# A change to a kernel

A Trainium2 kernel in Tile. Each change is traced through the code before it is run; then its result is given, and at the end why.

## The inputs

From the reference program:

~~~python
kernel_name = 'mk_gnn_resnorm_d1_gnn_r8_718a2d'
~~~

The reference program's inputs, by name, type and shape:

~~~text
x: float32 [6250, 64]
src: int32 [206250]
dst: int32 [206250]
edge_attr_64: float32 [206250, 64]
L0_gnn_Wq: float32 [3, 64, 64]
L0_gnn_bq: float32 [3, 64]
L0_gnn_Wk: float32 [3, 64, 64]
L0_gnn_bk: float32 [3, 64]
L0_gnn_Wv: float32 [3, 64, 64]
L0_gnn_bv: float32 [3, 64]
L0_gnn_We: float32 [3, 64, 64]
L0_gnn_Ws: float32 [3, 64, 64]
L0_gnn_bs: float32 [3, 64]
L0_gnn_ln_gamma: float32 [2, 64]
L0_gnn_ln_beta: float32 [2, 64]
~~~

## The kernel

This version passes the check below. Parts that the changes do not touch are left out, as marked.

~~~python
from contextlib import ExitStack
import concourse.bass as bass
import concourse.tile as tile
from concourse import mybir
from concourse.bass import ds
from concourse.masks import make_identity
from concourse._compat import with_exitstack
F32 = mybir.dt.float32
I32 = mybir.dt.int32
BF16 = mybir.dt.bfloat16
FP16 = mybir.dt.float16
F32R = mybir.dt.float32r
# ... lines 13 to 16 left out
P = 128
D = 64
L = 3
T = 4
CH = T * P
# ... lines 22 to 25 left out
W = 32
BITS = 5
FAR = 2.0**100
GS = 4
LB = 4
TC = 6
CE = TC * P
HT = TC // 2
# ... lines 34 to 68 left out
):
# ... lines 70 to 79 left out
    psum = ctx.enter_context(tc.tile_pool(name="psum", bufs=2, space=bass.MemoryType.PSUM))
    def ps(tag):
        return psum.tile([P, 512], F32, tag=tag, name=f"ps_{tag}")
# ... lines 83 to 100 left out
    pw = ps("a")
# ... lines 102 to 121 left out
    with tc.tile_pool(name="plan", bufs=1) as plan:
        NK = -(-NC // P)
        rows = plan.tile([P, NK, CH], I32, name="rows")
        first = plan.tile([P, NK], F32, name="first")
        last = plan.tile([P, NK], F32, name="last")
        nc.vector.memset(first, NONE)
        nc.vector.memset(last, -1.0)
        for k in range(NK):
            n = min(P, NC - k * P)
            nc.sync.dma_start(rows[:n, k, :], dst[k * P : k * P + n, :])
            nc.vector.tensor_reduce(first[:n, k : k + 1], rows[:n, k, :], AX.X, ALU.min)
            nc.vector.tensor_reduce(last[:n, k : k + 1], rows[:n, k, :], AX.X, ALU.max)
        nc.vector.tensor_scalar(first, first, -float(P), None, ALU.add)
# ... lines 135 to 142 left out
        p_lo, p_hi = ps("a"), ps("s")
        for k in range(NK):
            has = plan.tile([P, NB], F32, tag="has", bufs=2, name="has")
            nc.vector.tensor_scalar(has, base, first[:, k : k + 1], None, ALU.is_gt)
            nc.vector.scalar_tensor_tensor(has, base, last[:, k : k + 1], has, ALU.is_le, ALU.mult)
# ... lines 148 to 162 left out
        upto = plan.tile([NB, NB], F32, name="upto")
        nc.gpsimd.memset(upto, 1.0)
        nc.gpsimd.affine_select(
            out=upto, in_=upto, compare_op=ALU.is_ge, fill=0.0, base=0, pattern=[[1, NB]], channel_multiplier=-1
        )
        p_end, p_first = ps("p"), ps("g")
        nc.tensor.matmul(p_end[:, :NB], spread[:, 1, :], upto, start=True, stop=True)
# ... lines 170 to 218 left out
    for layer in range(L):
        table = dram.tile([NB * P, 2 * D], F32, name=f"table{layer}")
        with tc.tile_pool(name=f"node{layer}", bufs=2) as work:
            for g, n in groups:
                pt = ps("a")
# ... lines 224 to 227 left out
                pq = ps("s")
# ... lines 229 to 231 left out
                pe = ps("p")
# ... lines 233 to 235 left out
                for j in range(0, n, 2):
                    m = min(2, n - j)
                    pk = ps("g").rearrange("p (j c) -> p j c", j=2)
# ... lines 239 to 253 left out
        with tc.tile_pool(name=f"ahead{layer}", bufs=1) as ahead, tc.tile_pool(name=f"edge{layer}", bufs=2) as work:
            def load(pipe, iv):
                c = nc.values_load(
# ... lines 257 to 260 left out
                    skip_runtime_bounds_check_because="pairs of a block run from its first chunk to its last",
                )
                feat = pipe.intermediate_tile([P, T, 3 * D], F32, name="feat")
                to = pipe.intermediate_tile([P, CH], I32, name="to")
# ... lines 265 to 273 left out
                nc.sync.dma_start(to, dst[ds(c, 1), :].to_broadcast([P, CH]))
                nc.sync.dma_start(feat[:, :, 2 * D :], ea[ds(c, 1)].rearrange("o (t p) d -> p (o t) d", p=P))
                return feat, to, idx
            def attend(pipe, iv, loaded):
                feat, to, _ = loaded
                b = nc.values_load(
# ... lines 280 to 283 left out
                    skip_runtime_bounds_check_because="a count of blocks before the last",
# ... lines 285 to 288 left out
                nc.scalar.copy(q, qq[:, ds(b * P, P)])
                pt = ps("a")
# ... lines 291 to 293 left out
                nc.scalar.copy(featT, pt)
                p_s = ps("s")
                nc.tensor.matmul(p_s, q, featT, start=True, stop=True)
                score = work.tile([P, CH], F32, name="score")
                nc.vector.tensor_scalar(score, to, cur[:, 0:1], -BIG, ALU.not_equal, ALU.mult)
# ... lines 299 to 316 left out
                p_t = ps("p")
# ... lines 318 to 321 left out
                p_g = ps("g")
                for t in range(T):
                    vals = feat[:, t, :].rearrange("p (a d) -> p a d", d=D)[:, 0:3:2, :]
                    nc.tensor.matmul(
                        p_g[:, :P], probT[:, t * P : (t + 1) * P], vals, start=(t == 0), stop=(t == T - 1)
                    )
                nc.vector.scalar_tensor_tensor(
                    acc[:, ds(b * P, P)], acc[:, ds(b * P, P)], keep, p_g[:, :P], ALU.mult, ALU.add
# ... lines 330 to 333 left out
        with tc.tile_pool(name=f"post{layer}", bufs=2) as work:
# ... lines 335 to 337 left out
            for g, n in groups:
# ... lines 339 to 345 left out
                pt = ps("a")
# ... lines 347 to 349 left out
                nc.scalar.copy(wT[:, : n * P], pt[:, : n * P])
                po = ps("g")
# ... lines 352 to 364 left out
    with tc.tile_pool(name="end", bufs=1) as work:
# ... lines 366 to 403 left out
):
# ... lines 405 to 407 left out
    tiles = dst.shape[0] * T
    NT = (tiles - 1) // (LB * TC)
    REST = tiles - NT * LB * TC
    assert NT > LEAD[0] and REST <= TC
    NC = NT * LB + 1
    NK = -(-NC // P)
    R = P + 2
# ... lines 415 to 426 left out
    def size(k):
        return TC if k < NT else REST
# ... lines 429 to 432 left out
    feats = ctx.enter_context(tc.tile_pool(name="feats", bufs=FB))
    tos = ctx.enter_context(tc.tile_pool(name="tos", bufs=2))
    turns = ctx.enter_context(tc.tile_pool(name="turns", bufs=1))
    ahead = ctx.enter_context(tc.tile_pool(name="ahead", bufs=3))
    work = ctx.enter_context(tc.tile_pool(name="work", bufs=2))
# ... lines 438 to 441 left out
    sorts = early.enter_context(tc.tile_pool(name="sorts", bufs=2))
    psum = [early.enter_context(tc.tile_pool(name="psum0", bufs=1, space=bass.MemoryType.PSUM))]
    stock = [early.enter_context(tc.tile_pool(name="picks0", bufs=2))]
    bank_of = {"node": "g", "s0": "s", "s1": "s", "w0": "p", "w1": "p"}
    def ps(use):
        tag = bank_of.get(use, use)
        wide = 2 if len(psum) > 1 and tag == "x" else 1
        return psum[-1].tile(
            [P, wide * 512], F32, tag=tag, name=f"ps_{tag}", bufs={"a": 2, "x": 2}.get(tag, 1)
        )
# ... lines 452 to 456 left out
    def placed(layer, k):
        return k < NT and (layer > 0 or k >= U0)
    def picked(layer, k):
        if not placed(layer, k) or k < LEAD[layer]:
# ... lines 461 to 463 left out
    eaP = dram.tile([NT, P, LB * TC * D], F32, name="eaP")
# ... lines 465 to 468 left out
    HEAD = U0 * LB * TC
    src_a = const.tile([P, HEAD], I32, name="src_a")
    nc.sync.dma_start(src_a, src[:, :HEAD])
    src_b = const.tile([P, tiles], I32, name="src_b")
    loaded = {}
    filled = {}
    def fetch(layer, k):
        c0, m = batches[k]
        feat = feats.tile([P, LB * TC * 2 * D], F32, name="feat")
        if layer or placed(layer, k):
            half = feat[:, LB * TC * D :]
            if layer and placed(layer, k):
# ... lines 481 to 486 left out
        if not placed(layer, k):
# ... lines 488 to 501 left out
        feat = loaded[layer, k]
# ... lines 503 to 511 left out
    def indices(layer, k, c):
        i = (k * LB + c) * TC
# ... lines 514 to 521 left out
        pending.extend((layer, k, c) for c in range(batches[k][1]))
    def release(layer, upto, copy=nc.vector.tensor_copy):
        while pending and pending[0][0] == layer and pending[0][1] * LB + pending[0][2] < upto:
# ... lines 525 to 527 left out
            gate = gates.tile([P, TC], I32, name="gate")
            copy(gate[:, :n], index[:, i : i + n])
# ... lines 530 to 542 left out
    rows = [start[:, k * CE : (k + 1) * CE].bitcast(I32) for k in range(NK)]
    nc.vector.memset(rows[NK - 1], N)
    for k in range(NK):
# ... lines 546 to 548 left out
        nc.sync.dma_start(rows[k][:whole, :], dst[e0 : e0 + whole * CE].rearrange("(c e) -> c e", e=CE))
        if whole < n:
            e0 += whole * CE
            nc.sync.dma_start(
                rows[k][whole:n, : REST * P], dst[e0 : e0 + REST * P].rearrange("(c e) -> c e", e=REST * P)
# ... lines 554 to 580 left out
    places = dram.tile([NC, BITS + 1, CE], BF16, name="places")
# ... lines 582 to 586 left out
    tables = [dram.tile([(NB + 1) * P, R], F32, name=f"part{h}") for h in range(2)]
# ... lines 588 to 590 left out
    def locate(k, m):
        half = HE // 2
        for i in range(4):
# ... lines 594 to 596 left out
            bits = room[:, half : half + (BITS + 1) * half // 2].bitcast(BF16)
            bits = bits.rearrange("p (b e) -> p b e", b=BITS + 1)
            nc.vector.memset(bits[:m, BITS, :], 1.0)
            for b in reversed(range(BITS)):
                here = start[:, at] if b == BITS - 1 else place
# ... lines 602 to 608 left out
    bit = const.tile([P, BITS + 1], F32, name="bit")
    for b in (6, 5) + tuple(reversed(range(BITS))):
        h = bit[:, min(b, BITS) : min(b, BITS) + 1]
        nc.vector.tensor_scalar(h, own, 2.0**b, None, ALU.is_ge)
        nc.vector.scalar_tensor_tensor(own, h, -(2.0**b), own, ALU.mult, ALU.add)
    nc.vector.tensor_reduce(bit[:, BITS:], bit[:, :BITS], AX.X, ALU.add)
    nc.vector.tensor_scalar(bit[:, BITS:], bit[:, BITS:], -1.0, None, ALU.mult)
    nc.vector.tensor_scalar(bit[:, :BITS], bit[:, :BITS], 2.0, -1.0, ALU.mult, ALU.add)
    code = nodes.tile([P, GS * P], F32, name="qs", bufs=1)[:, : 2 * P]
    nc.vector.memset(code, 0.0)
    for j in range(LB):
        strip = slice(j * W, (j + 1) * W)
        for at in (j * (BITS + 1), P + j * W):
            nc.vector.tensor_copy(code[strip, at : at + BITS + 1], bit[strip, :])
    pc = ps("a")
    nc.tensor.transpose(pc[: LB * (BITS + 1), :P], code[:, : LB * (BITS + 1)], ident)
    nc.tensor.transpose(pc[:, P : 2 * P], code[:, P:], ident)
    codeT = const.tile([LB * (BITS + 1), P], BF16, name="codeT")
    nc.vector.tensor_scalar(codeT, pc[: LB * (BITS + 1), :P], FAR, None, ALU.mult)
# ... lines 628 to 633 left out
    for k in range(NK):
        n = min(P, NC - k * P)
        nc.vector.tensor_reduce(span[:n, k, 0:1], rows[k][:n, :], AX.X, ALU.min)
        nc.vector.tensor_reduce(span[:n, k, 1:2], rows[k][:n, :], AX.X, ALU.max)
# ... lines 638 to 644 left out
    def mask_out(k):
        n = min(P, NC - k * P)
        nc.vector.tensor_scalar(
            start[:n, k * CE : (k + 1) * CE], rows[k][:n], float(N), span[:n, k, 0:1], ALU.min, ALU.subtract
        )
    eq = const.tile([D, L, P], F32, name="eq")
    be = const.tile([P, L], F32, name="be")
    def widen(i):
        pw = ps("a")
# ... lines 654 to 674 left out
    def judge():
        for _ in range(3):
            yield
        first, last = ends[:, :, 0], ends[:, :, 1]
# ... lines 679 to 687 left out
        nc.vector.tensor_tensor(odd[:, 0, :], limit, first, ALU.is_gt)
# ... lines 689 to 694 left out
        nc.vector.tensor_tensor(odd[:, 1, :], first, limit, ALU.is_gt)
        nc.vector.tensor_tensor(odd[:, 0, :], odd[:, 0, :], odd[:, 1, :], ALU.max)
        yield
        nc.vector.scalar_tensor_tensor(odd[:, 1, :], last, -float(W), first, ALU.add, ALU.is_ge)
        nc.vector.tensor_tensor(odd[:, 0, :], odd[:, 0, :], odd[:, 1, :], ALU.max)
        yield
        nc.vector.scalar_tensor_tensor(
            odd[:, 1, : NC - 2], first[:, : NC - 2], float(W), first[:, 2:], ALU.add, ALU.is_gt
# ... lines 703 to 709 left out
    ROW_ONE, ROW_P, ROW_H, ROW_K = BITS, BITS + 1, BITS + 2, BITS + 3
# ... lines 711 to 719 left out
    odd = const.tile([P, GC * TC], BF16, name="odd")
    kbs = const.tile([P, NT, NP, LB], mybir.dt.uint8, name="kbs")
    four = const.tile([P, KB], F32, name="four")
    shift = const.tile([P, TC, 2], F32, name="shift")
    stamps = [const.tile([P, LB * TC, W], BF16, name=f"stamp{i}") for i in range(2)]
    def tools():
# ... lines 726 to 736 left out
        nc.vector.memset(odd.rearrange("p (c j s) -> p c j s", j=2, s=TC)[:, :, 1], 1.0)
# ... lines 738 to 744 left out
        at = [ident[:, i::W] for i in range(ROW_K + 1)]
# ... lines 746 to 757 left out
    def mark(g):
        c0 = g * GC
        m = min(GC, NT * LB - c0)
        n = m * TC
        H = 2 * m
        k, r0 = c0 // P, c0 % P
        S = src_b[:, c0 * TC : c0 * TC + n]
        misc = sorts.tile([P, ROWS, GC * TC], BF16, name="misc")[:, :, :n]
        pos = sorts.tile([P, GC * TC], F32, name="pos")[:, :n]
        room = sorts.tile([P, NW + 2, GC * TC], F32, name="spare", bufs=1)
# ... lines 768 to 772 left out
        flags = sorts.tile([P, 4, GC * TC], BF16, name="flags", bufs=1)
        adds = flags.rearrange("p r (i h) -> p r i h", i=HT)[:, :, :, :H]
        sofar = small.tile([1, NW, 2 * GC], F32, name="sofar", bufs=1)[:, :, :H]
        by = "p (h i) -> p h i"
# ... lines 777 to 790 left out
        total = ps("a")[0:1, : CELLS * H].rearrange("o (q h) -> o q h", q=CELLS)
# ... lines 792 to 809 left out
        for i in range(HT):
            before = ps("a")[:, : CELLS * H].rearrange("p (q h) -> p q h", q=CELLS)
# ... lines 812 to 834 left out
        pa = ps("a")
# ... lines 836 to 845 left out
        nc.scalar.copy(wide, el)
# ... lines 847 to 851 left out
        nc.scalar.copy(whole[0], S)
        nc.vector.copy_predicated(whole[0], wide.bitcast(I32), whole[1])
        nc.vector.tensor_scalar(whole[1], whole[0], P - 1, None, ALU.bitwise_and)
        nc.scalar.copy(misc[:, ROW_P - 1], whole[1])
# ... lines 856 to 859 left out
        nc.scalar.copy(misc[:, ROW_H - 1], other[0])
        nc.vector.tensor_scalar(other[1], whole[0], shift_by, KB - 1, ALU.logical_shift_right, ALU.bitwise_and)
        nc.scalar.copy(misc[:, ROW_K - 1], other[1])
        yield
        pn = ps("a")
        w0 = r0 // W * W
        wide = min(W, NC - k * P - w0)
        place = pn[:, : TC * wide].rearrange("p (t c) -> p c t", t=TC)[:, r0 - w0 : r0 - w0 + m]
        for t in range(TC):
# ... lines 869 to 874 left out
        nc.vector.tensor_copy(v.rearrange("p (c t) -> p c t", t=TC), place)
        for b in reversed(range(BITS)):
# ... lines 877 to 906 left out
    class Move:
# ... lines 908 to 913 left out
        def impress(self):
            misc, self.pos = marks[self.c0 // GC]
            self.at = (self.c0 % GC) * TC
            spots = slice(self.at, self.at + LB * TC)
            nc.scalar.copy(self.stamp[:, :, :BITS], misc[:, :BITS, spots].rearrange("p r c -> p c r"))
            nc.scalar.copy(
                self.stamp[:, :, ROW_P : ROW_K + 1], misc[:, BITS:, spots].rearrange("p r c -> p c r")
            )
        def row(self, h, i, t):
            for c in range(2 * i, 2 * i + 2):
                hit = sorts.tile([P, HE], BF16, name="hit", bufs=12)
                at = self.at + c * TC + h * HT + t
                nc.vector.tensor_scalar(hit, ruler, self.pos[:, at : at + 1], None, ALU.is_equal)
                self.hits[h, c, t] = hit
        def products(self, h, i, t):
            if not t:
                self.px = ps("x")
                if i:
                    self.pm = ps("m")
            for part in range(3):
                for j in range(2):
                    nc.tensor.matmul(
                        self.px[j * D : (j + 1) * D, :HE],
                        self.parts[2 * h + i].thirds[part][:, j, t * D : (t + 1) * D],
                        self.hits[h, 2 * i + j, t],
                        start=(t == 0 and part == 0),
                        stop=(t == HT - 1 and part == 2),
                    )
            if i:
                for c in range(LB):
                    nc.tensor.matmul(
                        self.pm[c * W : (c + 1) * W, :HE],
                        self.stamp[:, c * TC + h * HT + t, :],
# ... lines 947 to 952 left out
        def drain(self, h, i):
# ... lines 954 to 957 left out
            if i:
                if not h:
                    self.to = sorts.tile([P, CE], BF16, name="to", bufs=1)
                nc.scalar.copy(halves(self.to), spread(self.pm))
            if not h:
                self.eT[i] = sorts.tile([P, CE], F32, name="eT")
            nc.scalar.copy(halves(self.eT[i]), spread(self.px))
# ... lines 965 to 967 left out
        def across(self, i, h):
            pn = ps("a")
# ... lines 970 to 973 left out
            if placed(0, self.k):
                eN = filled[self.k][:, 2 * i * TC * D : 2 * (i + 1) * TC * D]
# ... lines 976 to 979 left out
            nc.scalar.copy(here, pn[:, :HE].rearrange("p (t j d) -> p t j d", j=2, d=D))
            kept = eaP[self.k, :, 2 * i * TC * D : 2 * (i + 1) * TC * D]
            if not placed(0, self.k):
# ... lines 983 to 988 left out
        def shade(self, h):
            if not h:
                self.mask = tos.tile([P, CE], BF16, name="mask", bufs=1)
            pm = ps("m")
            cols = slice(h * HE, (h + 1) * HE)
            nc.tensor.matmul(pm[:, :HE], codeW, self.to[:, cols], start=True, stop=True)
            nc.scalar.copy(self.mask[:, cols], pm[:, :HE])
            if h:
                nc.scalar.dma_start(maskS[self.k], self.mask)
        def index(self):
            k = self.k
            n = NP
            pi = ps("g")[:, : TC * 3 * LB].rearrange("p (t v c) -> p t v c", t=TC, v=3)
            pk = ps("a")[:LB, : n * P].rearrange("c (t h e) -> c t h e", t=n, h=2)
            those = self.to[:, : n * P].rearrange("p (t h e) -> p t h e", t=n, h=2)
            for h in range(2):
                nc.tensor.matmul(pk[:, :, h], keyc[:, h], those[:, :, h], start=True, stop=True)
            for t in range(TC):
                nc.tensor.matmul(
                    pi[:, t].rearrange("p v c -> p (v c)"),
                    self.to[:, t * P : (t + 1) * P],
# ... lines 1010 to 1013 left out
            mine = src_b[:, k * LB * TC : (k + 1) * LB * TC]
            nc.vector.tensor_tensor(
                mine.rearrange("p (c j t) -> p t c j", j=2, t=TC),
                pi[:, :, 0].rearrange("p t (c j) -> p t c j", j=2),
                shift.unsqueeze(2).to_broadcast([P, TC, LB // 2, 2]),
# ... lines 1019 to 1025 left out
            nc.scalar.copy(key.rearrange("c t e -> c (t e)"), pk.rearrange("c t h e -> c (t h e)"))
# ... lines 1027 to 1039 left out
    def sorter():
# ... lines 1041 to 1048 left out
        todo = [part for move in moves for part in move.parts]
        steps = [(part, t) for part in todo for t in range(HT)]
        for part in todo[:5]:
            part.load()
# ... lines 1053 to 1063 left out
        for n, move in enumerate(moves):
            if marked and (n + 2 >= len(moves) or moves[n + 2] is marked[0][1]):
                marking = mark(marked.pop(0)[0])
            for s in range(n * 4 * HT, (n + 1) * 4 * HT):
                part, t = steps[s]
                if part is move.parts[3] and not t and n + 1 < len(moves):
# ... lines 1070 to 1075 left out
                if n:
                    moves[n - 1].put(part.h, part.i, t)
                move.products(part.h, part.i, t)
# ... lines 1079 to 1085 left out
        for part in moves[-1].parts:
            for t in range(HT):
                moves[-1].put(part.h, part.i, t)
# ... lines 1089 to 1094 left out
    held = []
    lacking = []
    def split(w, y):
        at = w % HALF * WB
        here = parts[w // HALF][:, :, at : at + WB]
        nc.scalar.copy(here[:, 0], y)
# ... lines 1101 to 1123 left out
    class Picker:
        def __init__(self, layer):
# ... lines 1126 to 1129 left out
            self.free = list(range(self.room))
# ... lines 1131 to 1136 left out
        def aim(self):
            while self.free and self.todo and (self.layer, self.todo[0][0]) in self.ready:
# ... lines 1139 to 1150 left out
                at = self.free.pop(0)
                hot = stock[0].tile([P, NH, LB * P], F32R, name=f"hot{at}", bufs=1)[:, :, :n]
                first = t * LB * P
                for h in range(NH):
                    nc.vector.tensor_scalar(
                        hot[:, h], keys[self.layer, k][:, first : first + n], rank[:, h : h + 1], None, ALU.is_equal
                    )
                self.hots[k, t] = at, hot
        def swap(self, left=0):
            while len(self.swaps) > left:
# ... lines 1161 to 1163 left out
                nc.scalar.copy(spare, those[:, 0])
                nc.scalar.copy(those[:, 0], those[:, 1])
                nc.scalar.copy(those[:, 1], spare)
# ... lines 1167 to 1192 left out
        def batch(self, k):
            for pair, t0, m in self.picks(k):
# ... lines 1195 to 1198 left out
                px = ps(bank)[:, : m * 512].rearrange("p (t c b d) -> p t c b d", t=m, c=2, b=KB)
                for t in range(t0, t0 + m):
# ... lines 1201 to 1213 left out
                    if not any(t < more for more in self.plan[k][pair + 1 :]):
                        self.free.append(self.hots.pop((k, t))[0])
# ... lines 1216 to 1243 left out
    def project(layer, g, n, y):
        pt = ps("a")
# ... lines 1246 to 1250 left out
        pe = ps("a")
# ... lines 1252 to 1258 left out
        pk = ps("node")[:, : n * (D + 1)].rearrange("p (j c) -> p j c", j=n)
# ... lines 1260 to 1291 left out
    def finish(layer, g, n):
# ... lines 1293 to 1322 left out
        pt = ps("a")
# ... lines 1324 to 1326 left out
        nc.scalar.copy(wT[:, : n * P], pt[:, : n * P])
# ... lines 1328 to 1332 left out
        nc.vector.tensor_scalar(inv[:, :n], has, 1.0e-30, None, ALU.max)
        nc.vector.reciprocal(inv[:, :n], inv[:, :n])
        nc.vector.tensor_tensor(has, has, inv[:, :n], ALU.mult)
        vb = nodes.tile([P, GS, D], F32, name="vb", bufs=1)[:, :n]
        nc.vector.tensor_tensor(
            vb,
            bvb[:, layer : layer + 1, :].to_broadcast([P, n, D]),
            has.unsqueeze(2).to_broadcast([P, n, D]),
            ALU.mult,
        )
        nc.vector.tensor_tensor(vb, vb, sk[:, :, :D], ALU.add)
        yield
        po = ps("node")[:, : n * D].rearrange("p (j d) -> p j d", d=D)
        for j in range(n):
            nc.tensor.matmul(po[:, j, :], wT[:, j * P : (j + 1) * P], ve[:, layer, :], start=True, stop=True)
        y = nodes.tile([P, GS, D], F32, name="y")[:, :n]
        for j in range(n):
            nc.vector.scalar_tensor_tensor(
                y[:, j, :], po[:, j, :], inv[:, j : j + 1], vb[:, j, :], ALU.mult, ALU.add
            )
        nc.vector.tensor_scalar(y, y, 0.0, None, ALU.max)
        if layer < L - 1:
            yield from norm(y, n, layer, not at_end and g + 2 * GS > NB)
            if not at_end:
                yield
            nc.sync.dma_start(
                xts[layer + 1][g * P : (g + n) * P, :].rearrange("(j p) d -> p j d", p=P), y
            )
            written.add((layer, g))
            yield
            yield from project(layer + 1, g, n, y)
            return
        top = small.tile([P, GS], F32, name="high")[:, :n]
        nc.vector.tensor_reduce(top, y, AX.X, ALU.max)
        nc.vector.tensor_tensor(y, y, top.unsqueeze(2).to_broadcast([P, n, D]), ALU.subtract)
        ex = stock[0].tile([P, GS, D], F32, name="ex", bufs=1)[:, :n]
        nc.scalar.activation(ex, y, AF.Exp)
        if at_end:
            nc.scalar.preload_act_table(AF.Ln)
        nc.vector.tensor_tensor(y, y, xr, ALU.add)
        yield
        lse = small.tile([P, GS], F32, name="lse")
        nc.vector.tensor_reduce(lse[:, :n], ex, AX.X, ALU.add)
        nc.scalar.activation(lse[:, :n], lse[:, :n], AF.Ln)
        if at_end:
            nc.scalar.preload_act_table(AF.Sqrt)
        yield
        for j in range(n):
            nc.vector.tensor_scalar(y[:, j, :], y[:, j, :], lse[:, j : j + 1], None, ALU.subtract)
        yield from norm(y, n, None, not at_end and g + 2 * GS > NB)
        full = min(n, N // P - g)
        if full:
            nc.sync.dma_start(out[g * P : (g + full) * P, :].rearrange("(j p) d -> p j d", p=P), y[:, :full])
        if full < n:
            nc.sync.dma_start(out[(g + full) * P :, :], y[: N - (g + full) * P, full, :])
    active = []
    ending = []
    written = set()
    def advance(those=None):
        those = active if those is None else those
        for g in list(those):
            if next(g, those) is those:
                those.remove(g)
    class Unit:
        def __init__(self, layer, c, m):
            self.layer, self.c, self.m = layer, c, m
            self.rows = m * W
            self.k = c // LB
            self.tiles = size(self.k)
            self.cols = self.tiles * P
            self.halves = [slice(0, HE), slice(HE, self.cols)]
            self.q = ahead.tile([P, LB * W], F32, name="q")
            self.placed = placed(layer, self.k)
            self.plain = not layer and not self.placed
        def shade(self):
            if self.placed:
                self.mask = tos.tile([P, CE], BF16, name="shade")
                nc.sync.dma_start(self.mask, maskS[self.k])
        def cover(self):
            n = self.m * (BITS + 1)
# ... lines 1413 to 1418 stand in the diff
                nc.tensor.matmul(pc[: self.rows, :w], codeT[:n, : self.rows], to[:n, cols], start=True, stop=True)
                nc.scalar.copy(self.mask[: self.rows, cols], pc[: self.rows, :w])
        def ask(self):
            self.b = []
            for j in range(self.m):
                b = nc.values_load(
                    base[0:1, self.c + j : self.c + j + 1],
                    engines=(ENG.SP,),
                    min_val=0,
                    max_val=NB * P,
                    skip_runtime_bounds_check_because="the least of a chunk's nodes, NB*128 at most",
                )
                self.b.append(b)
                nc.sync.dma_start(self.q[:, j * W : (j + 1) * W], qq[self.layer][:, ds(b, W)])
        def feat(self, j):
            return loaded[self.layer, self.k][:, j]
        def across(self):
            self.featT = []
            if not self.placed:
                self.cover()
            for _ in range(self.m if self.layer else 1):
                self.more()
        def more(self):
            j = len(self.featT)
            if j == self.m:
                return
            if self.layer and j == LB - 1:
                self.featT.append(stock[0].tile([P, CE], F32, name="fourth", bufs=2))
            else:
                self.featT.append(work.tile([P, CE], F32, name="featT", bufs=6))
            if not self.plain:
                self.turned(j, True)
        def turned(self, j, back):
            kept = eaS[self.c + j, :, : self.cols]
            here = self.featT[j][D:, : self.cols]
            if back:
                nc.sync.dma_start(here, kept)
            else:
                nc.sync.dma_start(kept, here)
        def turn(self, j):
            self.more()
            if self.plain:
                for cols in self.halves:
                    pt = ps("a")
                    w = cols.stop - cols.start
                    for t in range(w // P):
                        rows = self.feat(j)[:, cols.start // P + t].rearrange("p h d -> p (h d)")
                        nc.tensor.transpose(pt[:, t * P : (t + 1) * P], rows, ident)
                    nc.scalar.copy(self.featT[j][:, cols], pt[:, :w])
                return
            pt = ps("a")
            n = self.tiles // 2
            assert 2 * n == self.tiles
            rows = self.feat(j)[:, :, 0].rearrange("p t d -> p (t d)")
            for t in range(n):
                nc.tensor.transpose(pt[:, t * P : (t + 1) * P], rows[:, 2 * t * D : 2 * (t + 1) * D], ident)
            featT = self.featT[j][:D, : self.cols].rearrange("d (i h e) -> d i h e", h=2, e=P)
            for h in range(2):
                nc.scalar.copy(
                    featT[:, :, h, :], pt[h * D : (h + 1) * D, : n * P].rearrange("d (i e) -> d i e", e=P)
                )
        def scores(self, h):
            n, cols = self.rows, self.halves[h]
            w = cols.stop - cols.start
            p_s = ps(f"s{h}")
            for j in range(self.m):
                rows = slice(j * W, (j + 1) * W)
                nc.tensor.matmul(p_s[rows, :w], self.q[:, rows], self.featT[j][:, cols], start=True, stop=True)
            self.scored = p_s
        def most(self, h):
            n, cols = self.rows, self.halves[h]
            w = cols.stop - cols.start
            p_s = self.scored
            if h and self.plain and self.k >= NT:
                self.turned(0, False)
            if not h:
                self.part = work.tile([P, R], F32, name="part", bufs=3)
                self.prob = work.tile([P, CE], F32, name="prob", bufs=1)
                self.top = small.tile([P, 2], F32, name="most")
            nc.vector.tensor_tensor_reduce(
                out=self.prob[:n, cols],
                in0=p_s[:n, :w],
                in1=self.mask[:n, cols],
                scale=1.0,
                scalar=self.top[:n, 0:1] if h else M_INIT,
                op0=ALU.add,
                op1=ALU.max,
                accum_out=self.top[:n, h : h + 1],
            )
            if not h:
                return
            neg = self.part[:n, P : P + 1]
            nc.vector.tensor_scalar(neg, self.top[:n, 1:2], -1.0, -M_INIT, ALU.mult, ALU.min)
            nc.scalar.activation(
                self.prob[:n, : self.cols],
                self.prob[:n, : self.cols],
                AF.Exp,
                bias=neg,
                accum_out=self.part[:n, P + 1 : P + 2],
            )
        def weights(self, h):
            n, cols = self.rows, self.halves[h]
            t0, m = h * HT, (cols.stop - cols.start) // P
            p_t = ps(f"w{h}")[:, : m * P].rearrange("p (t n) -> p t n", t=m)
            for t in range(m):
                at = (t0 + t) * P
                nc.tensor.transpose(p_t[:, t, :n], self.prob[:n, at : at + P], ident[:n, :n])
# ... lines 1526 to 1535 stand in the diff
                        p_g[rows, :].rearrange("n (h d) -> n h d", h=2),
                        self.probT[:, t, rows],
                        batch[:, j, t],
# ... lines 1539 to 1545 stand in the diff
                    continue
                nc.sync.dma_start(
                    tables[(self.c + j) % 2][ds(self.b[j], W), :], self.part[j * W : (j + 1) * W, :]
                )
    widen(0)
    first = begin(*groups[0])
    next(first)
    mask_out(0)
    rest = locate(0, U0 * LB)
    next(rest)
    release(0, LB + 1)
    next(first, None)
    next(rest)
    release(0, LB + 2)
    for _ in first:
        pass
    for _ in rest:
        pass
    release(0, LB + 3)
    nc.vector.tensor_copy(base, ends[:, :, 0])
    release(0, 2 * LB)
    active.append(begin(*groups[1]))
    active.append(divide())
    active.append(late())
    active.append(judge())
    advance()
    sorting = sorter()
    waiting = [begin(g, n) for g, n in groups[2:]]
    chunks = {}
    NU = len(units)
    def ask(layer, u):
        if u < NU:
            chunks[layer, u] = Unit(layer, *units[u])
            chunks[layer, u].ask()
    rooms = [(0, k) for k in range(2, FB)]
    def serve():
        while rooms:
            layer, k = rooms[0]
            if k < NU:
                if not (layer, k) in loaded:
                    fetch(layer, k)
                if not layer and placed(0, k) and k not in moved:
                    return
                await_turn(layer, k)
            elif layer + 1 < L and k - NU < FB:
                if not layer and k - NU not in crossed:
                    return
                fetch(layer + 1, k - NU)
            rooms.pop(0)
    def room(layer, k):
        rooms.append((layer, k))
        serve()
    def move(n):
        for _ in range(n):
            next(sorting, None)
            serve()
    keys = {}
    def decode(layer, k):
        n = picked(layer, k) if k < NT else 0
        if n and (layer, k) not in keys and (layer or k in moved):
            room = max(PICKS[layer]) * P
            keys[layer, k] = stock[0].tile([P, room], FP16, name="keys")
            nc.sync.dma_start(
                keys[layer, k][:, : n * P],
                keyS[k].rearrange("t c e -> (t c e)")[: n * P].partition_broadcast(P),
            )
    class Line:
# ... lines 1613 to 1625 stand in the diff
        def weights(self, u, h):
            if u >= 0:
                chunks[self.layer, u].weights(h)
        def products(self, u, h):
            if u >= 0:
                chunks[self.layer, u].scores(h)
        def most(self, u, h):
            if u >= 0:
                chunks[self.layer, u].most(h)
        def scores(self, u, h):
            self.products(u, h)
            self.most(u, h)
        def begun(self):
            for u in range(self.stored, self.summed):
                chunks[self.layer, u].store(0)
                self.halved = u
        def store(self):
            for u in range(self.stored, self.summed):
                chunks[self.layer, u].store(1 if self.halved == u else None)
                self.stored = u + 1
            ended = sum(units[self.stored - 1]) if self.stored else 0
            while self.todo and self.todo[0][0] <= ended:
                ending.append(finish(self.layer, *self.todo.pop(0)[1]))
    def step(n=1):
        for _ in range(n):
            advance()
    current = [0]
    def close_up(n=1):
        step(n)
        for _ in range(n):
            advance(ending)
        if lacking or held:
            reload(current[0] + 1)
    ask(0, 0)
    chunks[0, 0].across()
    chunks[0, 0].shade()
    serve()
    for layer in range(L):
        line = Line(layer)
        assert not picked(layer, 0)
        def free(u, j):
            lead = 2 * LB if not layer else min(2 * LB, LB + u)
            release(layer, u * LB + j + (0 if not layer else 1) + lead, nc.scalar.copy)
        picker = Picker(layer)
        for u in range(NU - 2):
            this = chunks[layer, u]
            picking = picker.batch(u + 1)
            n = len(picker.picks(u + 1))
# ... lines 1674 to 1680 stand in the diff
            for j in range(LB):
# ... lines 1682 to 1691 stand in the diff
                if j == 1:
                    line.begun()
                    if not layer and placed(0, u + 1):
                        line.most(u - 1, 1)
                a, b = -(-n * j // LB), -(-n * (j + 1) // LB)
                if layer:
# ... lines 1698 to 1704 stand in the diff
                    step()
                if not layer:
                    move(pace - pace // 2)
                    if j == 0:
                        line.most(u - 1, 0)
                    for _ in range(b - a):
                        next(picking, None)
                    move(pace // 2)
                    picker.evacuate()
                if j == 0:
                    if not layer:
                        line.products(u - 1, 1)
                        if not placed(0, u + 1):
                            line.most(u - 1, 1)
                    ask(layer, u + 1)
                    if not placed(layer, u + 1):
# ... lines 1721 to 1726 stand in the diff
                        chunks[layer, u + 1].shade()
                if j == 3:
                    line.store()
            assert next(picking, None) is None
            if any(not pair for _, pair, *_ in picker.swaps):
                picker.flush()
            picker.ready.update(keys)
            picker.aim()
            for k in range(u + 2, u + 4):
                decode(layer, k)
        picker.flush()
        more = layer + 1 < L
        for _ in sorting:
            pass
        serve()
        assert not picker.todo and not picker.hots
        if more:
            current[0] = layer
            lacking.extend(range(NW))
            if not layer:
                early.close()
                psum.append(ctx.enter_context(tc.tile_pool(name="psum", bufs=1, space=bass.MemoryType.PSUM)))
                bank_of.update({"g": "p", "node": "a", "s1": "p", "w0": "s"})
                stock[0] = ctx.enter_context(tc.tile_pool(name="picks", bufs=2))
                parts.append(stock[0].tile([P, 2, HALF * WB, D], F32R, name="parts", bufs=1))
        u = NU - 2
        full = chunks[layer, u]
        line.sums(u - 2)
        line.refill(u - 2)
        line.scores(u - 1, 0)
        full.turn(0)
        free(u, 0)
        line.scores(u - 1, 1)
        ask(layer, u + 1)
        last = chunks[layer, u + 1]
        last.across()
        last.shade()
        close_up()
        full.turn(1)
        free(u, 1)
        line.store()
        line.weights(u - 1, 0)
        close_up()
        full.turn(2)
        free(u, 2)
        line.weights(u - 1, 1)
        full.turn(3)
        free(u, 3)
        free(u, 4)
        assert not pending
        close_up()
        line.scores(u, 0)
        line.scores(u, 1)
        line.sums(u - 1)
        line.refill(u - 1)
# ... lines 1782 to 1787 stand in the diff
        line.scores(u + 1, 0)
        line.scores(u + 1, 1)
        line.sums(u)
        line.refill(u)
        line.store()
        close_up()
        line.weights(u + 1, 0)
        line.weights(u + 1, 1)
        close_up()
        line.sums(u + 1)
        line.refill(u + 1)
        line.store()
        close_up()
        if more:
            decode(layer + 1, 0)
            decode(layer + 1, 1)
            decode(layer + 1, 2)
            ask(layer + 1, 0)
            chunks[layer + 1, 0].across()
            chunks[layer + 1, 0].shade()
        while active or len(ending) > 1:
            close_up()
        while ending and (not more or (layer, groups[-1][0]) not in written):
            close_up()
        if more:
            assert all((layer, g) in written for g, n in groups)
            for k in range(FB):
                if (layer + 1, k) not in loaded:
                    fetch(layer + 1, k)
                if k:
                    await_turn(layer + 1, k)
                else:
                    gather_all(layer + 1, k)
            while lacking or held:
                reload(layer + 1)
            while ending:
                close_up()
def kernel_body(tc: tile.TileContext, *args):
    nc = tc.nc
    with tc.tile_pool(name="flag", bufs=1) as pool:
        irregular = pool.tile([1, 1], I32, name="irregular")
        with tc.manual_schedule(engines={ENG.PE, ENG.DVE, ENG.Activation, ENG.SP, ENG.Pool}):
            main_path(tc, *args, irregular)
        flag = nc.values_load(irregular[0:1, 0:1], min_val=0, max_val=1, skip_runtime_bounds_check_because="a comparison")
        with tc.If(flag > 0):
            general_path(tc, *args)
_W = ["Wq", "bq", "Wk", "bk", "Wv", "bv", "We", "Ws", "bs", "ln_gamma", "ln_beta"]
def kernel(**inputs):
    import numpy as np
    import concourse.bacc as bacc
    from concourse.bass_utils import run_bass_kernel_spmd
    x, src, dst, ea = (np.asarray(inputs[n]) for n in ("x", "src", "dst", "edge_attr_64"))
    N, E = x.shape[0], src.shape[0]
    NP, NC = -(-N // P) * P, -(-E // CH)
    EP = NC * CH
    arrays = {
        "x": np.concatenate([x, np.zeros((NP - N, D), x.dtype)]),
        "src": np.ascontiguousarray(
            np.concatenate([src, np.zeros(EP - E, src.dtype)]).reshape(NC, T, P).transpose(2, 0, 1).reshape(P, NC * T)
        ),
        "dst": np.concatenate([dst, np.full(EP - E, NP, dst.dtype)]).reshape(NC, CH),
        "ea": np.concatenate([ea, np.zeros((EP - E, D), ea.dtype)]).reshape(NC, CH, D),
    }
    for n in _W:
        arrays[n] = np.ascontiguousarray(inputs[f"L0_gnn_{n}"])
    arrays = {f"in_{n}": a for n, a in arrays.items()}
    nc = bacc.Bacc("TRN2", target_bir_lowering=False, num_devices=1)
    args = [nc.dram_tensor(n, a.shape, mybir.dt.from_np(a.dtype), kind="ExternalInput").ap() for n, a in arrays.items()]
    args.append(nc.dram_tensor("out_0", (N, D), F32, kind="ExternalOutput").ap())
    with tile.TileContext(nc) as tc:
        kernel_body(tc, *args)
    r = run_bass_kernel_spmd(nc, [arrays], core_ids=[0])
    return r.results[0]["out_0"]
~~~

## The check

Each version is built for the chip and then run in the instruction-level simulator with its race detector on. The run must end, and the outputs must be finite and agree with the reference within bounds. A version can fail by a data race, a semaphore race, a deadlock, NaN or inf, wrong values, a read of memory that it has not written, or a refusal by the build. The simulator fills memory that was never written with NaN and refuses most reads of bytes that still belong to an earlier tile. Tile gives a tile its slot at its first write; tiles of one tag take their slots in the order in which the code first writes them, while other ready work may be reordered; a deadlock over slots is found when the kernel is built.

## Change 1, to the kernel above

~~~diff
--- before.py
+++ after.py
@@ -1413,6 +1413,9 @@
             self.mask = tos.tile([P, CE], BF16, name="shade")
             to = self.mask
             nc.sync.dma_start(to[:n, :], places[self.c : self.c + self.m].rearrange("c b e -> (c b) e"))
+        def uncode(self):
+            n = self.m * (BITS + 1)
+            to = self.mask
             for cols in self.halves:
                 w = cols.stop - cols.start
                 pc = ps("a")
@@ -1526,10 +1529,12 @@
             if not h:
                 self.probT = work.tile([P, TC, P], F32, name="probT", bufs=1)
             nc.scalar.copy(self.probT[:, t0 : t0 + m, :n], p_t[:, :, :n])
-        def sums(self):
-            p_g = ps("g")[:, :P]
+        def sums(self, first, upto):
+            if not first:
+                self.summed = ps("g")[:, :P]
+            p_g = self.summed
             batch = loaded[self.layer, self.k]
-            for t in range(self.tiles):
+            for t in range(first, upto):
                 for j in range(self.m):
                     rows = slice(j * W, (j + 1) * W)
                     nc.tensor.matmul(
@@ -1539,7 +1544,8 @@
                         start=(t == 0),
                         stop=(t == self.tiles - 1),
                     )
-            nc.scalar.copy(self.part[: self.rows, :P], p_g[: self.rows, :])
+            if upto == self.tiles:
+                nc.scalar.copy(self.part[: self.rows, :P], p_g[: self.rows, :])
         def store(self, half=None):
             for j in range(self.m):
                 if half is not None and j // 2 != half:
@@ -1613,13 +1619,19 @@
         def __init__(self, layer):
             self.layer = layer
             self.todo = list(zip(done, groups))
-            self.stored = self.summed = 0
+            self.stored = self.summed = self.tile = 0
             self.halved = -1
-        def sums(self, u):
-            if u < 0:
+        def sums(self, u, upto=TC):
+            if u < self.summed:
                 return
-            chunks[self.layer, u].sums()
-            self.summed = u + 1
+            this = chunks[self.layer, u]
+            upto = min(upto, this.tiles)
+            if upto > self.tile:
+                this.sums(self.tile, upto)
+                self.tile = upto
+            if upto == this.tiles:
+                self.summed = u + 1
+                self.tile = 0
         def refill(self, u):
             if u >= 0:
                 room(self.layer, u + FB)
@@ -1674,7 +1686,7 @@
             pace = 0 if layer else 6 if u < 3 else 3
             while not opened:
                 move(1)
-            line.sums(u - 2)
+            line.sums(u - 2, 2)
             line.products(u - 1, 0)
             if waiting:
                 active.append(waiting.pop(0))
@@ -1682,10 +1694,15 @@
                 picker.quarter = j
                 if j == 2:
                     line.weights(u - 1, 0)
+                if j == 0:
+                    line.sums(u - 2, 3 if layer else 4)
                 this.turn(j)
                 if j == 0:
+                    line.sums(u - 2, 4 if layer else TC)
+                if j == 0 and not layer:
                     line.refill(u - 2)
-                free(u, j)
+                if j or not layer:
+                    free(u, j)
                 if j == 0 and layer:
                     line.most(u - 1, 0)
                     line.products(u - 1, 1)
@@ -1698,7 +1715,12 @@
                     for i in range(max(b - a, 1)):
                         next(picking, None)
                         if not i and not j:
+                            line.sums(u - 2, 5)
                             line.most(u - 1, 1)
+                    if not j:
+                        line.sums(u - 2)
+                        line.refill(u - 2)
+                        free(u, j)
                 if j == 0:
                     close_up()
                 else:
@@ -1721,6 +1743,8 @@
                         chunks[layer, u + 1].across()
                 if j == 2:
                     line.weights(u - 1, 1)
+                    if not this.placed:
+                        this.uncode()
                     decode(layer, u + 2)
                     if placed(layer, u + 1):
                         chunks[layer, u + 1].across()
@@ -1782,6 +1806,7 @@
         line.store()
         close_up()
         last.turn(0)
+        last.uncode()
         line.weights(u, 0)
         line.weights(u, 1)
         close_up()
~~~

### Trace

1. The diff, hunk by hunk.
- `cover` is split. The DMA of `places` into `self.mask` (tag `shade`, pool `tos`, 2 slots) stays, and the transposing matmul plus copy (PSUM tag `a`) moves to `uncode`.
- `Unit.sums` takes `first, upto`. It allocates `ps("g")` only at `first == 0`, keeps it in `self.summed`, and copies to `part` only at `upto == self.tiles`.
- `Line.__init__` and `Line.sums` gain the counter `tile` and the early return `u < self.summed`.
- The main loop spreads `line.sums(u - 2, ...)` over several places. For later layers `refill` and `free` at `j == 0` move after the picking loop.
- `this.uncode()` comes at `j == 2`, and `last.uncode()` follows `last.turn(0)` in the tail.

2. `uncode`: is the mask decoded before it is read?
- `chunks[0, 0].across()` runs `cover`, because unit 0 of layer 0 is not placed. At u=0, j=2, `if not this.placed: this.uncode()` decodes it.
- The first reader of that mask is `most`, in `line.most(u - 1, 0)`, one trip later at u=1. It comes after the decode in the code.
- For a middle unplaced unit of layer 0, `cover` happens in trip u through `chunks[layer, u + 1].across()` and `uncode` in trip u+1 at j=2, while `most` comes in trip u+2.
- For the last unit, k = NT is never placed (`placed` needs `k < NT`). `last.across()` covers, `last.uncode()` follows `last.turn(0)`, and `line.scores(u + 1, 0)` comes later.
- The unit NU-2 has k = NT-1. It would miss a decode if it were unplaced, since the tail never calls `full.uncode()`. `placed` is false there only for layer 0 with NT-1 < U0. U0 is in a left-out line, so this is noted and not decided.

3. Does the in-place decode lose its input? `to = self.mask` is read by the matmul for `cols`, and then `nc.scalar.copy(self.mask[: self.rows, cols], ...)` overwrites the same columns. The second half uses other columns. The name `n` is rebuilt in `uncode`, and `self.mask` was set by `cover`. This closes.

4. Line counters, by hand.
- u=0: `line.sums(-2, 2)` returns, since -2 < 0. u=1: -1 < 0 returns as well.
- u=2: unit 0 with upto 2, `self.tile` = 0, so `this.sums(0, 2)` issues t = 0, 1 and `tile` becomes 2. Later calls give (2, ...) and so on up to 6.
- At 6, `upto == this.tiles`, `summed` = 1 and `tile` = 0. Any repeat call on unit 0 returns, since 0 < 1.
- In the tail, `line.sums(u + 1)` uses `min(6, REST)`, so the shorter unit ends at its own count.
- `start=(t == 0)` and `stop=(t == self.tiles - 1)` still mark one accumulation group. The counters are sound.

5. Layer 0: does anything else take tag `g` while the group is open?
- `bank_of` has no entry for `g` at that time, so `ps("g")` has tag `g` and one buffer. `node` also maps to `g`, and `Move.index` asks for `ps("g")`.
- Trip u=2 issues `sums(0, 2)`, then `products(1, 0)` on tag `s`. At j=0 come `sums(0, 4)` through `3 if layer else 4`, `turn(0)` on tag `a`, and `sums(0, TC)`, which finishes with the copy.
- `step()`, `move(...)` and `close_up()` come only after that. No other request for `g` falls between the first and last matmul, so layer 0 closes.

6. Layer 1: which tags are used now? After the main loop of layer 0, and before its tail, the code runs `bank_of.update({"g": "p", "node": "a", "s1": "p", "w0": "s"})`. So `g` maps to `p`, `s0` to `s`, `s1` to `p`, `w0` to `s` and `w1` to `p`. The buffer count comes from `{"a": 2, "x": 2}.get(tag, 1)`, so `p` has one slot. With `x` at two tiles of two banks and `a` at two banks, `s` and `p` take the remaining two of the eight banks.

7. Trip u=2 of layer 1 in issue order.
- `line.sums(0, 2)`: `self.summed = ps("g")[:, :P]` is a `p` tile. Its first matmul takes the only `p` slot.
- `line.products(1, 0)`: `ps("s0")`, tag `s`.
- j=0: `line.sums(0, 3)`, `this.turn(0)` on `a`, `line.sums(0, 4)`. Four of six tiles are summed, and no copy has been issued because `upto == self.tiles` is false.
- `if j == 0 and layer:` then `line.most(1, 0)` and `line.products(1, 1)`. The latter calls `scores(1)`, where `p_s = ps(f"s{h}")` is `ps("s1")`, tag `p`.
- In the picking loop come `line.sums(0, 5)`, `line.most(1, 1)` and, after the loop, `line.sums(0)`, which issues t=5 and the copy.

8. Can `products(1, 1)` obtain the slot?
- Its matmul is the first write of a new `p` tile, so it needs the old `p` tile released. That release depends on all accessors of the old tile.
- Those accessors include the matmuls of t=4 and t=5 and `nc.scalar.copy(self.part[: self.rows, :P], ...)`, all written after `products(1, 1)`.
- Could the scheduler run t=4 and t=5 ahead of the scores? `main_path` runs inside `tc.manual_schedule(engines={ENG.PE, ...})`, which lists PE, and both sets are PE matmuls. With PE listed, its matmuls are issued in the order written, so a blocked score matmul holds back the sums that would free the slot.
- The cycle is: score matmul, then release of `p_g`, then the copy on ScalarE, then the matmul t=5, then the score matmul.

9. Is there a way out through the branch conditions?
- `line.products(u - 1, 1)` is not guarded by the picker. It runs for every u ≥ 1 of a later layer.
- `line.sums(u - 2, 4 if layer else TC)` stops at 4 in every later layer, and units with k < NT have 6 tiles.
- In the old code `chunks[self.layer, u].sums()` copied `p_g` out before `products(u - 1, 0)`, so the `p` slot was free by this point. The new order removes that.
- The cycle does not depend on data or timing.

10. Remaining places. The moved `refill(u - 2)` and `free(u, 0)` follow the completed `line.sums(u - 2)`, so a feature buffer is not handed on before its last reader is written. `begun` at j=1 sees `summed` advanced. The tail calls `line.sums` without a limit, so its group is finished in one go before the next `p` request.

11. Weighing. The possible missing decode of `full` in step 2 rests on a left-out value. The slot cycle of steps 7 and 8 is certain at layer 1, u=2, and Tile finds such a slot deadlock while building, before any run. The forecast is a deadlock over the single `p` PSUM slot.

Verdict before the run: it deadlocks (chance of passing: 4 in 100).

### Result

The version deadlocked.

~~~text
DeadlockException: Deadlock detected!
Tile feat_35769 (needed by I-35770, InstDMACopy from kernel.py::481) is waiting for a slot of tag 'feat' (without tag= or offset=, a tile's tag is its name) of pool 'feats' (bufs=4); all of that tag's slots are held by feat_34707, feat_34888, feat_34972, feat_35019.
Tile ps_p_35727 (needed by I-35728, InstMatmult from kernel.py::1489) is waiting for a slot of tag 'p' of pool 'psum' (bufs=1); all of that tag's slots are held by ps_p_35695.
If the tiles on a line above must be live at the same time, raise bufs= for their tag or give some of them another tag.
  line 1882, in kernel: with tile.TileContext(nc) as tc:
~~~

## Trying a fix

Steps 7 and 8 found it: `ps_p_35728`'s tile `ps_p_35727` is the second score tile, and `ps_p_35695` is the open sums tile holding the one `p` slot. `feat_35769` waits behind it. The second scores must follow the last sums, which also spares tag `s`.

~~~diff
--- before.py
+++ after.py
@@ -1706,5 +1706,4 @@
                 if j == 0 and layer:
                     line.most(u - 1, 0)
-                    line.products(u - 1, 1)
                 if j == 1:
                     line.begun()
@@ -1717,9 +1716,9 @@
                         if not i and not j:
                             line.sums(u - 2, 5)
-                            line.most(u - 1, 1)
                     if not j:
                         line.sums(u - 2)
                         line.refill(u - 2)
                         free(u, j)
+                        line.scores(u - 1, 1)
                 if j == 0:
                     close_up()
~~~

In later layers the sums tile is now copied out before the second score tile asks for `p`, and that score is read before `weights` needs `prob`. The spread sums and the split decode stay. With the sums complete, the feature slot frees as well. The remaining risks are the left-out choice of `bank` in the picker, which would deadlock if it were `p` while the sums are open, and the left-out `U0` behind the decode of unit NU-2. Chance of passing: 82 in 100.

The patched version passed the check.

The pass confirms that the cycle over `p` is gone, on these inputs and not on a chip. The patch cures the fault: the sums tile is copied out before the second scores ask for its slot. It gives up the second scores' overlap with the first quarter's picks. Mapping `s1` to `s` was not run. "`ps_p_35728`'s tile" is false: I-35728 is the matmul that needs `ps_p_35727`. The forecast's risks rested on left-out lines.

## Why change 1 failed

The deciding rule is that a one-slot tag must be released before its next first write; it comes from the code's buffer count and the message. In the passing kernel, `chunks[self.layer, u].sums()` ran whole, with its copy, before any `products` of the same trip of the main loop. That order kept the tag free for the second score tile.

On a chip. The build stops while the instructions are being ordered, so no program exists and nothing reaches a chip.

The trace in hindsight. The forecast was right, and by the true cause; steps 6 to 8 decided it. The second wait, on `feat`, was not foreseen; it went away with the first.

Step 1 is false in "the transposing matmul": the code has `nc.tensor.matmul` with `codeT`, a plain product.

Step 2's doubt about `full.uncode()` rested on the left-out U0. The patched version has the same tail and passed, so on these inputs that doubt did not come about.

To carry over. When an accumulation group is split and spread through a loop, list every request for its tag between the first matmul and the copy, using the tag map in force in that layer, and compare with the tag's buffer count.
